# A change to a kernel

A Trainium2 kernel in raw Bass for eight cores. Each change is traced through the code before it is run; then its result is given, and at the end why.

## The inputs

From the reference program:

~~~python
kernel_name = 'mk_prb_d1_jaxref_1024_55f674'
~~~

The reference program's inputs, by name, type and shape, before any split over the cores:

~~~text
L0_attn_inputs: float32 [4, 8192, 1024]
L0_attn_W1: float32 [1024, 2048]
L0_attn_b1: float32 [2048]
L0_attn_W2: float32 [1024, 1024]
L0_attn_b2: float32 [1024]
L0_attn_conv_shared_weight: float32 [16, 15]
L0_ffn_w1: float32 [4096, 1024]
L0_ffn_conv_w: float32 [4096, 1, 3]
L0_ffn_conv_b: float32 [4096]
L0_ffn_w2: float32 [1024, 4096]
~~~

## The kernel

This version passes the check below.

~~~python
import numpy as np
import ml_dtypes
from contextlib import ExitStack
import concourse.bass as bass
import concourse.mybir as mybir
from concourse.bass_utils import run_bass_kernel_spmd
F32 = mybir.dt.float32
BF16 = mybir.dt.bfloat16
FP8 = mybir.dt.float8e4
I32 = mybir.dt.int32
Alu = mybir.AluOpType
Act = mybir.ActivationFunctionType
AX = mybir.AxisListType
D = 1024
E2 = 2048
HID = 4096
KC = 8
NH = 16
NK = 15
CORE_T = 4096
PADL = 128
HALO = 128
IN_T = PADL + CORE_T + HALO
NT = 33
NO = 32
NX = 4
TW = 143
MAGIC = 12582912.0
RSQ = 1597463007.0
WIN = 256
NW = 16
HC = 32
STEPS = NW * HC
FW = 272
FP = 288
LAG = 14
C_MX, C_S2 = 6, 8
RND0 = 12
WIDE = 36
def f1_slot(k):
    return k % 4 if k < WIDE else k % 3
def f1_free(k):
    prev = [m for m in range(max(0, k - 7), k) if f1_slot(m) == f1_slot(k)]
    return prev[-1] + 1 if prev else 0
NU = 64
RING = 8
KEPT = 16
SUM_AT = 17
QU_FROM = 18
MU_ORDER = list(range(KEPT, NU)) + [0] + list(range(1, KEPT))
QU_LOADS = [0] + list(range(KEPT, NU))
N_LOADS = NU + len(QU_LOADS)
def load_unit(n):
    return MU_ORDER[n] if n < NU else QU_LOADS[n - NU]
def load_slot(n):
    if n < NU:
        u = MU_ORDER[n]
        if 1 <= u < KEPT:
            return u - 8 if u >= 12 else 8 + u
        return n % RING
    r = n - NU
    return r % 4 if r >= 33 else r % RING
def load_count(n):
    return sum(load_slot(m) == load_slot(n) for m in range(n + 1))
def qu_load(u):
    return MU_ORDER.index(u) if 1 <= u < KEPT else NU + QU_LOADS.index(u)
def loads_after(u):
    n0 = qu_load(u)
    later = [n for n in range(n0 + 1, N_LOADS) if load_slot(n) == load_slot(n0)]
    return later[:1]
def bg_units(p):
    if 4 <= p < SUM_AT - 1:
        i = sum(mu_step(t) for t in range(4, p))
        return [("mu", u) for u in range(i, min(NU, i + mu_step(p)))]
    if QU_FROM <= p < NT:
        i = sum(qu_step(t) for t in range(QU_FROM, p))
        return [("qu", u) for u in range(i, i + qu_step(p))]
    return []
def qu_step(p):
    return 5 if p in (21, 25, 29, 31) else 4
def mu_step(p):
    return {4: 4, 15: 5}.get(p, 5 + p % 2)
def build_nc():
    nc = bass.Bass("TRN2", target_bir_lowering=False)
    ap = lambda name, shape, dt, kind: nc.dram_tensor(name, shape, dt, kind=kind).ap()
    x_h = ap("xin", [IN_T, D], F32, "ExternalInput")
    W1_h = ap("W1", [D, E2], F32, "ExternalInput")
    b1_h = ap("b1g", [128, 514], F32, "ExternalInput")
    W2_h = ap("W2", [D, D], F32, "ExternalInput")
    b2b_h = ap("b2b", [128, D], F32, "ExternalInput")
    csw_h = ap("cswr", [128, NH * NK], F32, "ExternalInput")
    w1T_h = ap("fw1t", [D, HID], F32, "ExternalInput")
    cw_h = ap("fcw", [128, HC * 3], F32, "ExternalInput")
    cb_h = ap("fcb", [128, HC], F32, "ExternalInput")
    w2T_h = ap("fw2t", [HID, D], F32, "ExternalInput")
    idb_h = ap("identb", [128, 128], BF16, "ExternalInput")
    out_h = ap("out", [CORE_T, D], F32, "ExternalOutput")
    scr_n = ap("scr_n", [(NT + 1) * 128, D], BF16, "Internal")
    scr_r = ap("scr_r", [CORE_T, D], F32, "Internal")
    scr_T = ap("scr_T", [128 * NH * TW], BF16, "Internal")
    ctx = ExitStack()
    ps = lambda name, shape, dt: ctx.enter_context(nc.psum_tensor(name, shape, dt))
    sem = lambda name: ctx.enter_context(nc.semaphore(name))
    sbk = lambda c, name, shape, dt=F32: c.enter_context(nc.sbuf_tensor(name, shape, dt))
    sb = lambda name, shape, dt=F32: sbk(ctx, name, shape, dt)
    q1 = sb("q1", [128, KC * HID], FP8)
    q2 = sb("q2", [128, HC * D], FP8)
    idb = sb("idb", [128, 128], BF16)
    idf = sb("idf", [128, 128])
    cwc = sb("cw_c", [128, HC * 3])
    cbc = sb("cb_c", [128, HC])
    qsum = sb("qsum", [128, 2 * 64])
    qsc = sb("qsc", [128, 8])
    rsp = sb("rsp", [128, 6], BF16)
    rspt = sb("rspt", [128, 4])
    onesb = sb("onesb", [128, 128], BF16)
    nTw = sb("nTw", [128, 2 * KC * FP], BF16)
    ca = ExitStack()
    sa = lambda name, shape, dt=F32: sbk(ca, name, shape, dt)
    W1s = sa("W1s", [128, KC * E2], BF16)
    xn = sa("xn", [128, D])
    xnT = sa("xnT", [128, 2 * D], BF16)
    xnb = sa("xnb", [128, D], BF16)
    nbf = sa("nbf", [128, 3 * D], BF16)
    sg = sa("sg", [128, 2 * 512])
    stg = sa("stg", [128, 4 * D])
    W2s = sa("W2s", [128, KC * D], BF16)
    convT = sa("convT", [128, KC * WIN], BF16)
    xglu = sa("xglu", [128, 5 * D], BF16)
    Tz = sa("Tz", [128, NH * TW], BF16)
    b2b = sa("b2b_c", [128, D])
    xr = sa("xr", [128, NX * D])
    rt = sa("rt", [128, 2 * D])
    brow = sa("brow", [128, 512], BF16)
    lnc = sa("lnc", [128, 4 * 24])
    ca.close()
    cf = ExitStack()
    sf = lambda name, shape, dt=F32: sbk(cf, name, shape, dt)
    tapA = sf("tapA", [128, 4 * WIN])
    y4 = sf("y4", [128, 2 * 4 * WIN])
    ab4 = sf("ab4", [128, 2 * 4 * WIN])
    mx = sf("mx", [128, 4 * WIN])
    mf = sf("mf", [128, WIN])
    srow = sf("srow", [128, WIN])
    s2b = sf("s2b", [128, 2 * WIN])
    fcol = sf("fcol", [128, 16])
    h2a = sf("h2a", [128, HC * WIN])
    h2b = sf("h2b", [128, HC * WIN])
    n2T = sf("n2T", [128, 2 * HC * 128], BF16)
    qt = sf("qt", [128, 2 * D])
    ro = sf("ro", [128, 2 * D])
    cf.close()
    h2 = [h2a, h2b]
    bk = [ps(f"bk{i}", [128, 512], F32) for i in range(6)]
    bT = ps("bT", [128, 1024], BF16)
    bC = ps("bC", [128, 512], F32)
    bTf = bT[:].bitcast(F32)
    q1f = q1[:].bitcast(F32)
    q2f = q2[:].bitcast(F32)
    land = [q1f[:, i * D:(i + 1) * D] for i in range(8)] + [q2f[:, i * D:(i + 1) * D] for i in range(8)]
    fex = rt[:, 0:240]
    fmx = rt[:, 240:256]
    b1f = rt[:, 512:1024]
    b1m = rt[:, 1024:1026]
    b1h = rt[:, 1536:1792].bitcast(BF16)
    stgb = stg[:].bitcast(BF16)
    Zs = stgb[:, 0:NH * 143]
    zrow = stgb[:, 4 * D:5 * D]
    xT2 = convT[:, 0:D]
    f1bank = [bk[0], bk[1], bk[2], bk[3]]
    f2bank = [(bk[3], bk[4]), (bk[5], bTf)]
    d_c = sem("d_filter_in")
    d_id = sem("d_identity")
    d_b1 = sem("d_b1_in")
    d_cw = sem("d_cw_consts")
    d_z = sem("d_zeros")
    d_t1 = sem("d_filter_stored")
    d_t2 = sem("d_toeplitz")
    d_w1 = [[sem(f"d_W1_{s}_{i}") for i in range(KC)] for s in range(2)]
    d_w2 = [sem(f"d_W2_{i}") for i in range(KC)]
    d_x = [sem(f"d_x{i}") for i in range(NX)]
    d_r = [sem("d_r0"), sem("d_r1")]
    d_n = [sem("d_n0"), sem("d_n1"), sem("d_n2")]
    d_bg = [sem(f"d_stage{i}") for i in range(8 + 12)]
    d_nw = [sem("d_win0"), sem("d_win1")]
    d_rl = [sem("d_resid0"), sem("d_resid1")]
    d_xa = [sem("d_x_added0"), sem("d_x_added1")]
    d_o = [sem("d_out0"), sem("d_out1")]
    p_set = sem("p_memsets")
    p_rs = sem("p_rstd")
    p_ch = sem("p_chain")
    p_q = sem("p_h_scaled")
    a_exp = sem("a_exp")
    a_w1 = sem("a_W1_cast")
    p_xb = sem("p_xn_bf16")
    a_xT = sem("a_xnT")
    a_sg = [sem("a_gate0"), sem("a_gate1")]
    a_cT = sem("a_convT")
    a_abs = sem("a_abs_sum")
    a_t = sem("a_w_scaled")
    a_q = sem("a_w_ternary")
    a_A = sem("a_tap_mid")
    a_h = sem("a_silu")
    a_ab = sem("a_abs_h")
    a_s2 = sem("a_s2b")
    v_ch = sem("v_chain")
    v_fs = sem("v_filter_shifted")
    v_f = sem("v_filter")
    v_bp = sem("v_b1_parts")
    v_id = sem("v_identity_f32")
    v_w1 = sem("v_W1_cast")
    p_w1 = sem("p_W1_cast")
    p_w2 = sem("p_W2_cast")
    v_bn = sem("v_stats")
    v_xn = sem("v_xn")
    v_n = sem("v_n_bf16")
    v_gl = [sem("v_glu0"), sem("v_glu1")]
    v_r = sem("v_attn")
    v_cl = sem("v_w_clipped")
    v_sp = sem("v_scale_split")
    v_qs = sem("v_scales")
    v_B = sem("v_tap_left")
    v_Y = sem("v_taps")
    v_m = sem("v_running_max")
    v_fo = sem("v_max_folded")
    v_sr = sem("v_scale_rows")
    v_q = sem("v_h_rounded")
    v_o = sem("v_out")
    t_x = sem("t_xnT")
    t_w = [sem("t_W1_set0"), sem("t_W1_set1")]
    t_cv = sem("t_conv")
    t_o = sem("t_W2")
    t_sc = sem("t_scale_sum")
    t_f1 = sem("t_ffn1")
    t_mx = sem("t_maxT")
    t_s2 = sem("t_scaleT")
    t_f2 = sem("t_ffn2")
    def slot_buf(i):
        if i < 4:
            return stg[:, i * D:(i + 1) * D]
        return land[i + 8] if i < 8 else land[i - 8]
    xs = lambda p: xr[:, (p % NX) * D:(p % NX + 1) * D]
    xv = lambda t: t.rearrange("p (k c) -> p k c", k=KC)
    def xnT_of(p):
        return xT2 if p == 2 else xnT[:, (p % 2) * D:(p % 2 + 1) * D]
    def w1_banks(p, s):
        return (bk[2 * p], bk[2 * p + 1]) if p < 3 else (bk[2 * s], bk[2 * s + 1])
    def conv_use(p, u):
        return 4 * ((p - 3) // 2) + u + 1
    def is_conv(p):
        return p % 2 == 1 and 3 <= p <= 33
    def is_w2(p):
        return p % 2 == 0 and 4 <= p <= 34
    def sp_n(e, p):
        e.wait_ge(v_n, p + 1)
        e.dma_start(out=scr_n[128 * (p + 1):128 * (p + 2), :],
                    in_=nbf[:, (p % 3) * D:(p % 3 + 1) * D]).then_inc(d_n[p % 3], 16)
    def sp_r(e, t):
        e.wait_ge(v_r, 2 * t + 2)
        e.dma_start(out=scr_r[t * 128:(t + 1) * 128, :], in_=rt[:, (t % 2) * D:(t % 2 + 1) * D]).then_inc(d_r[t % 2], 16)
    def sp_x(e, p):
        if p >= NX:
            e.wait_ge(v_xn, p - NX + 1)
        e.dma_start(out=xs(p), in_=x_h[PADL + 128 * p:PADL + 128 * (p + 1), :]).then_inc(d_x[p % NX], 16)
    def w1_load(e, s, kc):
        e.dma_start(out=land[s * KC + kc].rearrange("p (h c) -> p h c", h=2),
                    in_=W1_h[kc * 128:(kc + 1) * 128, :].rearrange("p (h c) -> p h c", h=2)[:, :, s * 512:(s + 1) * 512]
                    ).then_inc(d_w1[s][kc], 16)
    def sp_win(e, w):
        if w >= 2:
            e.wait_ge(t_f1, HC * (w - 1))
        nw = nTw[:, (w % 2) * KC * FP:(w % 2 + 1) * KC * FP].rearrange("p (k c) -> p k c", k=KC)
        r0 = 128 + WIN * w - 1
        e.dma_start_transpose(out=nw[:, :, 0:FW], in_=scr_n[r0:r0 + FW, :]).then_inc(d_nw[w % 2], 16)
    def sp_resid(e, t):
        if t >= 2:
            e.wait_ge(d_o[t % 2], 16 * (t // 2))
        o = (t % 2) * D
        e.dma_start(out=ro[:, o:o + D], in_=scr_r[t * 128:(t + 1) * 128, :]).then_inc(d_rl[t % 2], 16)
    def sp_out(e, t):
        e.wait_ge(v_o, 2 * t + 2)
        e.dma_start(out=out_h[t * 128:(t + 1) * 128, :], in_=ro[:, (t % 2) * D:(t % 2 + 1) * D]).then_inc(d_o[t % 2], 16)
    def w2_load(e, kc):
        if kc % 2 == 0:
            e.wait_ge(v_w1, kc // 2 + 1)
        else:
            e.wait_ge(a_w1, kc // 2 + 1)
        e.dma_start(out=land[kc], in_=W2_h[kc * 128:(kc + 1) * 128, :]).then_inc(d_w2[kc], 16)
    def sp(e):
        sp_x(e, 0)
        sp_x(e, 1)
        w1_load(e, 0, 0)
        sp_x(e, 2)
        for kc in range(2, KC, 2):
            w1_load(e, 0, kc)
        for kc in range(KC - 2):
            w1_load(e, 1, kc)
        sp_x(e, 3)
        for kc in range(KC - 2, KC):
            w1_load(e, 1, kc)
        e.wait_ge(v_f, 1)
        e.dma_start(out=scr_T.rearrange("(t c) -> t c", t=128), in_=Zs).then_inc(d_t1, 16)
        sp_x(e, 4)
        e.wait_ge(p_set, 3)
        e.dma_start(out=scr_n[120:128, :], in_=zrow[0:8, :]).then_inc(d_z, 16)
        sp_n(e, 0)
        sp_n(e, 1)
        sp_x(e, 5)
        for kc in range(4):
            w2_load(e, kc)
        sp_n(e, 2)
        sp_x(e, 6)
        e.wait_ge(d_t1, 16)
        e.dma_start(out=Tz[:, 0:NH * TW - 1],
                    in_=scr_T[0:128 * (NH * TW - 1)].rearrange("(t c) -> t c", t=128)).then_inc(d_t2, 16)
        for kc in range(4, KC):
            w2_load(e, kc)
        sp_n(e, 3)
        sp_x(e, 7)
        for p in range(3, 33):
            if is_w2(p - 1):
                sp_r(e, p - 4)
            if p + 5 < NT:
                sp_x(e, p + 5)
            if p + 1 < NT:
                sp_n(e, p + 1)
            if is_w2(p):
                sp_r(e, p - 4)
            if p in (24, 28):
                e.wait_ge(d_z, 16)
                e.wait_ge(d_n[0], 16 * 2)
                e.wait_ge(d_n[1], 16 * 2)
                e.wait_ge(d_n[2], 16 * 2)
                sp_win(e, (p - 24) // 4)
        for i in range(3):
            e.wait_ge(d_n[i], 16 * 11)
        sp_r(e, 29)
        sp_r(e, 30)
        sp_r(e, 31)
        e.wait_ge(d_r[0], 16 * 16)
        e.wait_ge(d_r[1], 16 * 16)
        sp_resid(e, 0)
        sp_resid(e, 1)
        for t in range(NO):
            if t % 2 == 0 and t // 2 + 2 < NW:
                sp_win(e, t // 2 + 2)
            sp_out(e, t)
            if t + 2 < NO:
                sp_resid(e, t + 2)
        e.wait_ge(d_o[0], 16 * 16)
        e.wait_ge(d_o[1], 16 * 16)
    def pool_rstd(e, p):
        c = (p % 4) * 24
        v, y, t = lnc[:, c + 14:c + 15], lnc[:, c + 15:c + 16], lnc[:, c + 16:c + 17]
        yi = y.bitcast(I32)
        e.wait_ge(v_bn, p + 1)
        base = 10 * p
        e.tensor_scalar(yi, v.bitcast(I32), -0.5, RSQ, Alu.mult, Alu.add).then_inc(p_ch, 1)
        for it in range(3):
            e.wait_ge(p_ch, base + 3 * it + 1)
            e.tensor_scalar(t, y, y, v, Alu.mult, Alu.mult).then_inc(p_ch, 1)
            e.wait_ge(p_ch, base + 3 * it + 2)
            e.tensor_scalar(t, t, -0.5, 1.5, Alu.mult, Alu.add).then_inc(p_ch, 1)
            e.wait_ge(p_ch, base + 3 * it + 3)
            e.tensor_tensor(y, y, t, Alu.mult).then_inc(p_ch, 1)
        e.wait_ge(p_ch, base + 10)
        e.nop().then_inc(p_rs, 1)
    def pool_xb(e, p):
        e.wait_ge(v_xn, p + 1)
        if p:
            e.wait_ge(t_x, p)
        e.tensor_copy(xnb[:], xn[:]).then_inc(p_xb, 1)
    def pool_w1(e, kc):
        e.wait_ge(d_w1[1][kc], 16)
        e.tensor_copy(W1s[:, kc * E2:(kc + 1) * E2].rearrange("p (h c) -> p h c", h=2)[:, :, 512:1024],
                      land[KC + kc].rearrange("p (h c) -> p h c", h=2)).then_inc(p_w1, 1)
    def pool_w2(e, kc):
        e.wait_ge(d_w2[kc], 16)
        e.tensor_copy(W2s[:, kc * D:(kc + 1) * D], land[kc]).then_inc(p_w2, 1)
    def pool_xr(e, t):
        e.wait_ge(d_rl[t % 2], 16 * (t // 2 + 1))
        o = (t % 2) * D
        e.dma_start(out=ro[:, o:o + D], in_=x_h[PADL + t * 128:PADL + (t + 1) * 128, :],
                    accum_op=Alu.add).then_inc(d_xa[t % 2], 16)
    def pool(e):
        e.memset(onesb[:], 1.0).then_inc(p_set, 1)
        e.memset(Zs, 0.0).then_inc(p_set, 1)
        e.memset(zrow, 0.0).then_inc(p_set, 1)
        pool_rstd(e, 0)
        pool_xb(e, 0)
        pool_rstd(e, 1)
        pool_xb(e, 1)
        pool_rstd(e, 2)
        pool_xb(e, 2)
        pool_w1(e, 0)
        pool_w1(e, 2)
        pool_w1(e, 4)
        pool_w1(e, 6)
        pool_rstd(e, 3)
        pool_xb(e, 3)
        e.dma_start(out=b2b[:], in_=b2b_h[:]).then_inc(d_cw, 16)
        e.dma_start(out=cwc[:], in_=cw_h[:]).then_inc(d_cw, 16)
        e.dma_start(out=cbc[:], in_=cb_h[:]).then_inc(d_cw, 16)
        pool_rstd(e, 4)
        pool_xb(e, 4)
        pool_rstd(e, 5)
        for kc in range(4):
            pool_w2(e, kc)
        for p in range(3, NT):
            if p + 2 < NT and p < 5:
                pool_xb(e, p + 2)
            if p == 3:
                for kc in range(4, KC):
                    pool_w2(e, kc)
            if p + 3 < NT:
                pool_rstd(e, p + 3)
            if p + 2 < NT and p >= 5:
                pool_xb(e, p + 2)
        e.wait_ge(v_r, 64)
        e.wait_ge(d_r[0], 16 * 16)
        e.wait_ge(d_r[1], 16 * 16)
        for w in range(NW):
            e.wait_ge(a_s2, w + 1)
            for c in range(8):
                ch8 = 8 * w + c
                t, hq = c // 4, c % 4
                if ch8 >= 2:
                    e.wait_ge(v_q, ch8 - 1)
                hin = h2[w % 2][:, hq * 8 * WIN:(hq + 1) * 8 * WIN].rearrange("p (h c) -> p h c", h=8)
                sv = s2b[:, (w % 2) * WIN + t * 128:(w % 2) * WIN + (t + 1) * 128]
                e.tensor_tensor(qt[:, (ch8 % 2) * D:(ch8 % 2 + 1) * D].rearrange("p (h c) -> p h c", h=8),
                                hin[:, :, t * 128:(t + 1) * 128], sv[:, None, :].to_broadcast([128, 8, 128]),
                                Alu.mult).then_inc(p_q, 1)
                if hq == 2:
                    pool_xr(e, 2 * w + t)
    def pe_tx(e, p):
        e.wait_ge(p_xb, p + 1)
        if p:
            e.wait_ge(a_xT, p)
        for kc in range(KC):
            i = e.transpose(bT[:, kc * 128:(kc + 1) * 128], xnb[:, kc * 128:(kc + 1) * 128], idb[:])
        i.then_inc(t_x, 1)
    def w1_cast_wait(e, s, kc):
        if kc % 2 == 0:
            e.wait_ge(p_w1 if s else v_w1, kc // 2 + 1)
        else:
            e.wait_ge(a_w1, 4 * s + kc // 2 + 1)
    def pe_w1(e, p, s, ks):
        g, a = w1_banks(p, s)
        xT = xnT_of(p)
        for kc in ks:
            if kc == 0:
                e.wait_ge(a_xT, p + 1)
                if p >= 3:
                    e.wait_ge(v_gl[s], p)
                    e.wait_ge(v_gl[1], p - 2)
                elif s == 1:
                    e.wait_ge(v_gl[0], p + 1)
            if p == 0:
                w1_cast_wait(e, s, kc)
            lhs = xT[:, kc * 128:(kc + 1) * 128]
            w = W1s[:, kc * E2:(kc + 1) * E2]
            first = kc == 0 and (s == 0 or p < 3)
            end = p >= 3 and s == 1 and kc == KC - 1
            e.matmul(g[:, 0:512], lhs, w[:, D + 512 * s:D + 512 * s + 512], start=first, stop=end,
                     skip_group_check=True)
            i = e.matmul(a[:, 0:512], lhs, w[:, 512 * s:512 * s + 512], start=first, stop=end,
                         skip_group_check=True)
        if p >= 3 and s == 1 and ks[-1] == KC - 1:
            i.then_inc(t_w[1], 1)
    def pe_bias_half(e, p, s):
        if p == 0 and s == 0:
            e.wait_ge(v_bp, 1)
            e.wait_ge(p_set, 1)
        g, a = w1_banks(p, s)
        for b, q in ((g, 2 + s), (a, s)):
            i = e.matmul(b[:, 0:512], onesb[32 * q:32 * q + 32, :], brow[32 * q:32 * q + 32, :],
                         start=False, stop=True, skip_group_check=True)
        i.then_inc(t_w[s], 1)
    def pe_bias(e, p):
        e.wait_ge(v_gl[1], p)
        for b, q in ((0, 2), (1, 0), (2, 3), (3, 1)):
            i = e.matmul(bk[b][:, 0:512], onesb[32 * q:32 * q + 32, :], brow[32 * q:32 * q + 32, :],
                         start=(b >= 2), stop=(b < 2), skip_group_check=True)
        i.then_inc(t_w[0], 1)
    def pe_conv(e, p, u):
        G = (p - 3) // 2
        n = conv_use(p, u)
        if n > 1:
            e.wait_ge(a_cT, n - 1)
        e.wait_ge(v_gl[u // 2], min(2 * G + 3, NT))
        if n == 1:
            e.wait_ge(d_t2, 16)
        for cc in range(2):
            for j, (tau, lo, hi, o) in enumerate(((2 * G, 7, 142, 0), (2 * G + 1, 0, 135, 121),
                                                  (2 * G + 2, 0, 7, 249), (2 * G - 1, 135, 142, 0))):
                if tau < 0:
                    continue
                for hp in range(2):
                    h = 4 * u + 2 * cc + hp
                    i = e.matmul(bC[hp * 64:(hp + 1) * 64, cc * 256 + o:cc * 256 + o + hi - lo],
                                 xglu[:, (tau % 5) * D + h * 64:(tau % 5) * D + (h + 1) * 64],
                                 Tz[:, h * TW + lo:h * TW + hi],
                                 start=(cc == 0 and j == 0), stop=True, skip_group_check=True)
        i.then_inc(t_cv, 1)
    def pe_w2(e, t):
        G = t // 2
        e.wait_ge(a_cT, 4 * G + 4)
        if t:
            e.wait_ge(v_r, 2 * t)
        else:
            e.wait_ge(v_gl[1], 3)
        for j in range(KC):
            if t == 0:
                e.wait_ge(p_w2, j + 1)
            lhs = convT[:, j * WIN + (t % 2) * 128:j * WIN + (t % 2 + 1) * 128]
            e.matmul(bk[4][:, 0:512], lhs, W2s[:, j * D:j * D + 512], start=(j == 0), stop=(j == KC - 1))
            i = e.matmul(bk[5][:, 0:512], lhs, W2s[:, j * D + 512:(j + 1) * D], start=(j == 0), stop=(j == KC - 1))
        i.then_inc(t_o, 1)
    def pe_f1(e, k):
        w, hc = k // HC, k % HC
        bank = f1bank[f1_slot(k)]
        if hc == 0:
            e.wait_ge(d_nw[w % 2], 16 * (w // 2 + 1))
        if k == 0:
            e.wait_ge(a_q, NU // 2)
            e.wait_ge(v_gl[0], NT)
            e.wait_ge(a_sg[1], NT)
        if f1_free(k):
            e.wait_ge(v_Y, f1_free(k))
        for kc in range(KC):
            o = ((w % 2) * KC + kc) * FP
            i = e.matmul(bank[:, 0:258], q1[:, kc * HID + hc * 128:kc * HID + (hc + 1) * 128],
                         nTw[:, o:o + 258], start=(kc == 0), stop=(kc == KC - 1))
        i.then_inc(t_f1, 1)
    def pe_f2(e, v):
        t, u = v // 16, v % 16
        s = t % 2
        b0, b1 = f2bank[s]
        if u == 0 and t >= 2:
            e.wait_ge(v_o, 2 * (t - 1))
        if v == 0:
            e.wait_ge(a_q, NU)
            e.wait_ge(v_gl[1], NT)
            e.wait_ge(v_r, 64)
        if u % 4 == 0:
            e.wait_ge(v_q, 4 * t + u // 4 + 1)
        for hc in (2 * u, 2 * u + 1):
            lhs = n2T[:, (s * HC + hc) * 128:(s * HC + hc + 1) * 128]
            e.matmul(b0[:, 0:512], lhs, q2[:, hc * D:hc * D + 512],
                     start=(hc == 0), stop=(hc == HC - 1))
            i = e.matmul(b1[:, 0:512], lhs, q2[:, hc * D + 512:(hc + 1) * D],
                         start=(hc == 0), stop=(hc == HC - 1))
        i.then_inc(t_f2, 1)
    def pe(e):
        e.wait_ge(d_id, 16)
        pe_tx(e, 0)
        pe_w1(e, 0, 0, range(0, 5))
        pe_tx(e, 1)
        pe_w1(e, 0, 0, range(5, KC))
        pe_bias_half(e, 0, 0)
        pe_w1(e, 1, 0, range(0, 4))
        pe_tx(e, 2)
        pe_w1(e, 1, 0, range(4, KC))
        pe_bias_half(e, 1, 0)
        pe_w1(e, 2, 0, range(0, KC))
        pe_bias_half(e, 2, 0)
        pe_w1(e, 0, 1, range(0, KC))
        pe_bias_half(e, 0, 1)
        pe_w1(e, 1, 1, range(0, KC))
        pe_bias_half(e, 1, 1)
        pe_tx(e, 3)
        pe_w1(e, 2, 1, range(0, KC))
        pe_bias_half(e, 2, 1)
        for p in range(3, NT):
            nx = p + 1 < NT
            if p % 2 == 1 and p >= 5:
                pe_w2(e, p - 4)
            if nx:
                pe_tx(e, p + 1)
            if is_conv(p) and p != SUM_AT:
                pe_conv(e, p, 0)
            if p == SUM_AT:
                e.wait_ge(v_sp, 1)
                e.wait_ge(a_cT, 4 * ((SUM_AT - 3) // 2))
                for k3 in range(3):
                    i = e.matmul(bC[:, 0:2], onesb[:], rsp[:, 2 * k3:2 * k3 + 2], start=(k3 == 0), stop=(k3 == 2))
                i.then_inc(t_sc, 1)
            pe_w1(e, p, 0, range(0, KC))
            pe_bias(e, p)
            if p == SUM_AT:
                e.wait_ge(v_qs, 1)
                pe_conv(e, p, 0)
            if is_conv(p):
                pe_conv(e, p, 1)
            if is_w2(p):
                pe_w2(e, p - 4)
            pe_w1(e, p, 1, range(0, 4))
            if is_conv(p):
                pe_conv(e, p, 2)
            pe_w1(e, p, 1, range(4, KC))
            if is_conv(p):
                pe_conv(e, p, 3)
        pe_w2(e, 29)
        for u in range(4):
            pe_conv(e, 33, u)
            pe_f1(e, u)
        pe_w2(e, 30)
        pe_f1(e, 4)
        pe_f1(e, 5)
        pe_w2(e, 31)
        for k in range(STEPS + HC + LAG):
            w, j = k // HC - 1, k % HC
            if 0 <= w < NW and j == C_MX:
                if w == 0:
                    e.wait_ge(v_id, 1)
                e.wait_ge(v_fo, w + 1)
                if w:
                    e.wait_ge(a_s2, w)
                for t in range(2):
                    i = e.transpose(bC[:, t * 128:(t + 1) * 128], mf[:, t * 128:(t + 1) * 128], idf[:])
                i.then_inc(t_mx, 1)
            if 0 <= w < NW and j == C_S2:
                e.wait_ge(v_sr, w + 1)
                for t in range(2):
                    i = e.transpose(bC[:, 256 + t * 128:256 + (t + 1) * 128], srow[:, t * 128:(t + 1) * 128], idf[:])
                i.then_inc(t_s2, 1)
            if k % 2 == 0:
                if 6 <= k < STEPS:
                    pe_f1(e, k)
                    pe_f1(e, k + 1)
                v = k - HC - LAG
                if v >= 0:
                    pe_f2(e, v)
                    pe_f2(e, v + 1)
    def bg_load(e, n):
        u = load_unit(n)
        if u < 32:
            src = w1T_h[(u // 4) * 128:(u // 4 + 1) * 128, (u % 4) * D:(u % 4 + 1) * D]
        else:
            src = w2T_h[(u - 32) * 128:(u - 31) * 128, :]
        e.dma_start(out=slot_buf(load_slot(n)), in_=src).then_inc(d_bg[load_slot(n)], 16)
    def act_mu(e, n):
        buf = slot_buf(load_slot(n))
        e.wait_ge(d_bg[load_slot(n)], 16 * load_count(n))
        u = load_unit(n)
        out = buf
        if 1 <= u < KEPT:
            out = land[0]
            e.wait_ge(a_abs, n)
        e.activation(out, buf, Act.Abs, accum_out=qsum[:, u:u + 1]).then_inc(a_abs, 1)
        m = n + RING - 1
        if n == 0:
            e.wait_ge(p_w1, KC // 2)
            e.wait_ge(a_w1, KC)
            for m in range(4, RING):
                bg_load(e, m)
        else:
            e.wait_ge(a_abs, n)
            if m == NU - KEPT + 1:
                e.wait_ge(p_w2, KC)
            if m < NU + 4:
                bg_load(e, m)
    def act_bg(e, kind, u):
        if kind == "mu":
            act_mu(e, u)
            return
        n = qu_load(u)
        buf = slot_buf(load_slot(n))
        e.wait_ge(d_bg[load_slot(n)], 16 * load_count(n))
        if u == 0:
            e.wait_ge(v_qs, 1)
        e.activation(buf, buf, Act.Copy, bias=MAGIC, scale=qsc[:, 2 + u // 32:3 + u // 32]).then_inc(a_t, 1)
        if u:
            act_bg_fin(e, u - 1)
    def act_bg_fin(e, u):
        buf = slot_buf(load_slot(qu_load(u)))
        e.wait_ge(v_cl, u + 1)
        if u < 32:
            dst = q1[:, (u // 4) * HID + (u % 4) * D:(u // 4) * HID + (u % 4 + 1) * D]
        else:
            dst = q2[:, (u - 32) * D:(u - 31) * D]
        e.activation(dst, buf, Act.Copy, bias=-MAGIC, saturate=False).then_inc(a_q, 1)
        if u >= 1:
            for n in loads_after(u - 1):
                e.wait_ge(a_q, u)
                bg_load(e, n)
    def act_xT(e, p):
        e.wait_ge(t_x, p + 1)
        if p >= 3:
            e.wait_ge(t_w[1], p - 1)
        e.activation(xnT_of(p), bT[:], Act.Copy).then_inc(a_xT, 1)
    def act_sig(e, p, s):
        e.wait_ge(t_w[s], p + 1)
        if p:
            e.wait_ge(v_gl[s], p)
        e.activation(sg[:, s * 512:(s + 1) * 512], w1_banks(p, s)[0][:, 0:512], Act.Sigmoid).then_inc(a_sg[s], 1)
    def act_cv(e, p, u):
        n = conv_use(p, u)
        e.wait_ge(t_cv, n)
        if u == 0 and n > 1:
            e.wait_ge(t_o, 2 * ((p - 3) // 2))
        e.activation(convT[:, 2 * u * WIN:(2 * u + 2) * WIN], bC[:, 0:512], Act.Copy).then_inc(a_cT, 1)
    def act_A(e, k):
        hc = k % HC
        bank = f1bank[f1_slot(k)]
        e.wait_ge(t_f1, k + 1)
        if k >= 4:
            e.wait_ge(v_Y, k - 3)
        e.activation(tapA[:, (k % 4) * WIN:(k % 4 + 1) * WIN], bank[:, 1:1 + WIN], Act.Identity,
                     bias=cbc[:, hc:hc + 1], scale=cwc[:, hc * 3 + 1:hc * 3 + 2]).then_inc(a_A, 1)
    def act_silu(e, Q):
        w, q = Q // 8, Q % 8
        e.wait_ge(v_Y, 4 * Q + 4)
        if w >= 2 and q == 0:
            e.wait_ge(p_q, 8 * (w - 1))
        if Q == 8:
            e.wait_ge(d_r[0], 16 * 16)
            e.wait_ge(d_r[1], 16 * 16)
        e.activation(h2[w % 2][:, q * 1024:(q + 1) * 1024], y4[:, (Q % 2) * 1024:(Q % 2 + 1) * 1024],
                     Act.Silu).then_inc(a_h, 1)
    def act_abs(e, Q):
        w, q = Q // 8, Q % 8
        e.wait_ge(a_h, Q + 1)
        if Q >= 2:
            e.wait_ge(v_m, 7 * ((Q - 2) // 8) + max((Q - 2) % 8, 1))
        e.activation(ab4[:, (Q % 2) * 1024:(Q % 2 + 1) * 1024], h2[w % 2][:, q * 1024:(q + 1) * 1024],
                     Act.Abs).then_inc(a_ab, 1)
    def act_w1(e, s, ks):
        for kc in ks:
            e.wait_ge(d_w1[s][kc], 16)
            e.activation(W1s[:, kc * E2:(kc + 1) * E2].rearrange("p (h c) -> p h c", h=2)[:, :, s * 512:(s + 1) * 512],
                         land[s * KC + kc].rearrange("p (h c) -> p h c", h=2), Act.Copy).then_inc(a_w1, 1)
    def act(e):
        e.dma_start(out=idb[:], in_=idb_h[:]).then_inc(d_id, 16)
        e.dma_start(out=rt[:, 512:1026], in_=b1_h[:]).then_inc(d_b1, 16)
        e.dma_start(out=fex, in_=csw_h[:]).then_inc(d_c, 16)
        for kc in range(1, KC, 2):
            w1_load(e, 0, kc)
        e.wait_ge(v_fs, 1)
        e.activation(fex, fex, Act.Exp).then_inc(a_exp, 1)
        act_w1(e, 0, (1,))
        act_xT(e, 0)
        act_w1(e, 0, (3, 5))
        act_xT(e, 1)
        act_w1(e, 0, (7,))
        act_xT(e, 2)
        act_sig(e, 0, 0)
        act_sig(e, 1, 0)
        act_w1(e, 1, (1, 3))
        act_sig(e, 2, 0)
        act_w1(e, 1, (5, 7))
        act_sig(e, 0, 1)
        act_sig(e, 1, 1)
        act_xT(e, 3)
        e.wait_ge(d_t1, 16)
        e.wait_ge(d_z, 16)
        for n in range(4):
            bg_load(e, n)
        for p in range(3, 34):
            units = bg_units(p)
            conv = is_conv(p) and p < NT
            if 1 <= p <= NT:
                act_sig(e, p - 1, 1)
            if is_conv(p - 1):
                act_cv(e, p - 1, 3)
            if conv:
                for kind, u in units[0:1]:
                    act_bg(e, kind, u)
            if p + 1 < NT:
                act_xT(e, p + 1)
            if conv:
                act_cv(e, p, 0)
                for kind, u in units[1:2]:
                    act_bg(e, kind, u)
            elif p < NT:
                for kind, u in units[0:1]:
                    act_bg(e, kind, u)
                act_sig(e, p, 0)
                for kind, u in units[1:2]:
                    act_bg(e, kind, u)
            if p < NT and conv:
                act_sig(e, p, 0)
                act_cv(e, p, 1)
                act_cv(e, p, 2)
                for kind, u in units[2:]:
                    act_bg(e, kind, u)
            else:
                for kind, u in units[2:]:
                    act_bg(e, kind, u)
            if units and units[-1] == ("qu", NU - 1):
                act_bg_fin(e, NU - 1)
        e.wait_ge(t_w[1], NT)
        e.wait_ge(v_gl[1], NT)
        for i in range(3):
            e.wait_ge(d_n[i], 16 * 11)
        for u in range(4):
            act_cv(e, 33, u)
            act_A(e, u)
        for k in range(STEPS + HC + LAG):
            w, j = k // HC - 1, k % HC
            if 4 <= k < STEPS:
                act_A(e, k)
            if k >= 4 and k % 4 == 0 and k // 4 - 1 < STEPS // 4:
                act_silu(e, k // 4 - 1)
            if k >= 4 and k % 4 == 1 and k // 4 - 1 < STEPS // 4:
                act_abs(e, k // 4 - 1)
            if 0 <= w < NW and j == C_S2:
                e.wait_ge(t_s2, w + 1)
                if w >= 2:
                    e.wait_ge(p_q, 8 * (w - 1))
                e.activation(s2b[:, (w % 2) * WIN:(w % 2 + 1) * WIN], bC[:, 256:512], Act.Copy).then_inc(a_s2, 1)
    chain = [0]
    def ch(i):
        chain[0] += 1
        i.then_inc(v_ch, 1)
    def cw(e):
        e.wait_ge(v_ch, chain[0])
    def dve_filter_shift(e):
        f3 = fex.rearrange("p (a b) -> p a b", b=NK)
        m3 = fmx.rearrange("p (a b) -> p a b", b=1)
        e.wait_ge(d_c, 16)
        ch(e.reduce_max(m3, f3, AX.X))
        cw(e)
        e.tensor_sub(f3, f3, m3.to_broadcast([128, NH, NK])).then_inc(v_fs, 1)
    def dve_filter(e):
        f3 = fex.rearrange("p (a b) -> p a b", b=NK)
        m3 = fmx.rearrange("p (a b) -> p a b", b=1)
        e.wait_ge(a_exp, 1)
        ch(e.reduce_sum(m3, f3, AX.X))
        cw(e)
        ch(e.reciprocal(fmx, fmx))
        cw(e)
        e.wait_ge(p_set, 2)
        e.tensor_mul(Zs.rearrange("p (a b) -> p a b", b=143)[:, :, 0:NK], f3,
                     m3.to_broadcast([128, NH, NK])).then_inc(v_f, 1)
    def dve_b1_parts(e):
        e.wait_ge(d_b1, 16)
        ch(e.tensor_copy(b1h, b1f))
        cw(e)
        ch(e.scalar_tensor_tensor(b1f, b1h, b1m[:, 0:1], b1f, Alu.mult, Alu.add))
        cw(e)
        ch(e.tensor_copy(b1h, b1f))
        cw(e)
        ch(e.scalar_tensor_tensor(b1f, b1h, b1m[:, 1:2], b1f, Alu.mult, Alu.add))
        cw(e)
        e.tensor_copy(brow[:], b1f).then_inc(v_bp, 1)
    def dve_w1(e, s, ks):
        for kc in ks:
            e.wait_ge(d_w1[s][kc], 16)
            e.tensor_copy(W1s[:, kc * E2:(kc + 1) * E2].rearrange("p (h c) -> p h c", h=2)[:, :, s * 512:(s + 1) * 512],
                          land[s * KC + kc].rearrange("p (h c) -> p h c", h=2)).then_inc(v_w1, 1)
    def ln_a(e, p):
        c = (p % 4) * 24
        e.wait_ge(d_x[p % NX], 16 * (p // NX + 1))
        ch(e.bn_stats(lnc[:, c:c + 6], xs(p)[:, 0:512]))
        ch(e.bn_stats(lnc[:, c + 6:c + 12], xs(p)[:, 512:1024]))
        cw(e)
        ch(e.bn_aggr(lnc[:, c + 12:c + 14], lnc[:, c:c + 12]))
        cw(e)
        e.tensor_scalar_add(lnc[:, c + 14:c + 15], lnc[:, c + 13:c + 14], 1e-5).then_inc(v_bn, 1)
    def ln_b(e, p):
        c = (p % 4) * 24
        e.wait_ge(p_rs, p + 1)
        if p:
            e.wait_ge(v_n, p)
        e.tensor_scalar(xn[:], xs(p), lnc[:, c + 12:c + 13], lnc[:, c + 15:c + 16],
                        Alu.subtract, Alu.mult).then_inc(v_xn, 1)
    def ln_q(e, p):
        c = (p % 4) * 24
        e.wait_ge(v_xn, p + 1)
        ch(e.reduce_max(lnc[:, c + 17:c + 18], xn[:], AX.X, apply_absolute_value=True))
        cw(e)
        ch(e.tensor_scalar(lnc[:, c + 18:c + 19], lnc[:, c + 17:c + 18], 1e-5, 1.0 / 127.0, Alu.max, Alu.mult))
        cw(e)
        ch(e.reciprocal(lnc[:, c + 19:c + 20], lnc[:, c + 18:c + 19]))
        cw(e)
    def ln_c(e, p):
        c = (p % 4) * 24
        e.wait_ge(p_xb, p + 1)
        ch(e.tensor_scalar(xn[:], xn[:], lnc[:, c + 19:c + 20], MAGIC, Alu.mult, Alu.add))
        cw(e)
        if p >= 3:
            e.wait_ge(d_n[p % 3], 16 * (p // 3))
        e.tensor_scalar(nbf[:, (p % 3) * D:(p % 3 + 1) * D], xn[:], MAGIC, lnc[:, c + 18:c + 19], Alu.subtract, Alu.mult).then_inc(v_n, 1)
    def dve_glu(e, p, s):
        e.wait_ge(a_sg[s], p + 1)
        n = p - 5
        if n >= 0:
            G = (n - 1) // 2 + 1 if n % 2 else n // 2
            e.wait_ge(t_cv, min(4 * G + 2 * s + 2, 64))
        e.tensor_tensor(xglu[:, (p % 5) * D + 512 * s:(p % 5) * D + 512 * s + 512],
                        w1_banks(p, s)[1][:, 0:512], sg[:, s * 512:(s + 1) * 512], Alu.mult).then_inc(v_gl[s], 1)
    def dve_r(e, t):
        e.wait_ge(t_o, t + 1)
        if t == 0:
            e.wait_ge(d_cw, 48)
            e.wait_ge(v_f, 1)
        if t >= 2:
            e.wait_ge(d_r[t % 2], 16 * (t // 2))
        r = rt[:, (t % 2) * D:(t % 2 + 1) * D]
        e.tensor_add(r[:, 0:512], bk[4][:, 0:512], b2b[:, 0:512]).then_inc(v_r, 1)
        e.tensor_add(r[:, 512:1024], bk[5][:, 0:512], b2b[:, 512:1024]).then_inc(v_r, 1)
    def dve_clip(e, kind, u):
        if kind == "mu":
            return
        buf = slot_buf(load_slot(qu_load(u)))
        e.wait_ge(a_t, u + 1)
        e.tensor_scalar(buf, buf, MAGIC + 1.0, MAGIC - 1.0, Alu.min, Alu.max).then_inc(v_cl, 1)
    def dve_scales_split(e):
        e.wait_ge(a_abs, NU)
        S = qsc[:, 0:2]
        ch(e.reduce_sum(S.rearrange("p (a b) -> p a b", b=1),
                        qsum[:, 0:64].rearrange("p (a b) -> p a b", b=32), AX.X))
        cw(e)
        ch(e.tensor_copy(rsp[:, 0:2], S))
        cw(e)
        ch(e.tensor_copy(rspt[:, 0:2], rsp[:, 0:2]))
        cw(e)
        ch(e.tensor_sub(rspt[:, 2:4], S, rspt[:, 0:2]))
        cw(e)
        ch(e.tensor_copy(rsp[:, 2:4], rspt[:, 2:4]))
        cw(e)
        ch(e.tensor_copy(rspt[:, 0:2], rsp[:, 2:4]))
        cw(e)
        ch(e.tensor_sub(rspt[:, 2:4], rspt[:, 2:4], rspt[:, 0:2]))
        cw(e)
        e.tensor_copy(rsp[:, 4:6], rspt[:, 2:4]).then_inc(v_sp, 1)
    def dve_scales(e):
        e.wait_ge(t_sc, 1)
        ch(e.tensor_scalar(qsc[:, 0:2], bC[:, 0:2], 1.0 / (HID * D), 1e-5, Alu.mult, Alu.max))
        cw(e)
        ch(e.reciprocal(qsc[:, 2:4], qsc[:, 0:2]))
        e.wait_ge(d_cw, 48)
        ch(e.tensor_scalar_mul(cwc[:], cwc[:], qsc[:, 0:1]))
        cw(e)
        e.nop().then_inc(v_qs, 1)
    def tap_bufs(k):
        return (f1bank[f1_slot(k)], (k % HC) * 3, tapA[:, (k % 4) * WIN:(k % 4 + 1) * WIN],
                y4[:, (k % 8) * WIN:(k % 8 + 1) * WIN])
    def dve_tap_left(e, k):
        bank, c, A, Y = tap_bufs(k)
        e.wait_ge(a_A, k + 1)
        e.scalar_tensor_tensor(A, bank[:, 0:WIN], cwc[:, c:c + 1], A, Alu.mult, Alu.add).then_inc(v_B, 1)
    def dve_tap_right(e, k):
        bank, c, A, Y = tap_bufs(k)
        e.wait_ge(v_B, k + 1)
        if k >= 8 and k % 4 == 0:
            e.wait_ge(a_h, k // 4 - 1)
        e.scalar_tensor_tensor(Y, bank[:, 2:2 + WIN], cwc[:, c + 2:c + 3], A,
                               Alu.mult, Alu.add).then_inc(v_Y, 1)
    def dve_max(e, Q):
        w, q = Q // 8, Q % 8
        if q == 0:
            return
        e.wait_ge(a_ab, Q + 1)
        b0, b1 = ab4[:, 0:1024], ab4[:, 1024:2048]
        if q == 1:
            if w:
                e.wait_ge(v_fo, w)
            e.tensor_max(mx[:], b0, b1).then_inc(v_m, 1)
        else:
            e.wait_ge(v_m, 7 * w + q - 1)
            e.tensor_max(mx[:], mx[:], b1 if q % 2 else b0).then_inc(v_m, 1)
    def dve_fold(e, w):
        e.wait_ge(v_m, 7 * w + 7)
        ch(e.tensor_max(mx[:, 0:512], mx[:, 0:512], mx[:, 512:1024]))
        cw(e)
        if w:
            e.wait_ge(t_mx, w)
        e.tensor_max(mf[:], mx[:, 0:256], mx[:, 256:512]).then_inc(v_fo, 1)
    def dve_s2(e, w):
        e.wait_ge(t_mx, w + 1)
        o = (w % 2) * 8
        am, c2, s2, ec = (fcol[:, o + 2 * i:o + 2 * i + 2] for i in range(4))
        ch(e.reduce_max(am.rearrange("p (a b) -> p a b", b=1),
                        bC[:, 0:256].rearrange("p (a b) -> p a b", b=128), AX.X))
        cw(e)
        ch(e.tensor_scalar(c2, am, 1e-5, 1.0 / 127.0, Alu.max, Alu.mult))
        cw(e)
        ch(e.reciprocal(s2, c2))
        cw(e)
        if w:
            e.wait_ge(t_s2, w)
        e.tensor_copy(srow[:].rearrange("p (a b) -> p a b", b=128),
                      s2.rearrange("p (a b) -> p a b", b=1).to_broadcast([128, 2, 128])).then_inc(v_sr, 1)
        if w >= 2:
            e.wait_ge(v_o, 4 * (w - 1))
        ch(e.tensor_scalar_mul(ec, c2, qsc[:, 1:2]))
    def dve_round(e, c8):
        t, hq = c8 // 4, c8 % 4
        e.wait_ge(p_q, c8 + 1)
        if t >= 2:
            e.wait_ge(t_f2, 16 * (t - 2) + 4 * (hq + 1))
        o = ((t % 2) * HC + 8 * hq) * 128
        e.tensor_scalar(n2T[:, o:o + 1024], qt[:, (c8 % 2) * D:(c8 % 2 + 1) * D], MAGIC, MAGIC,
                        Alu.add, Alu.subtract).then_inc(v_q, 1)
    def dve_out(e, t):
        w = t // 2
        e.wait_ge(t_f2, 16 * (t + 1))
        e.wait_ge(d_xa[t % 2], 16 * (t // 2 + 1))
        if t % 2 == 0:
            cw(e)
        ec = fcol[:, (w % 2) * 8 + 6 + t % 2:(w % 2) * 8 + 7 + t % 2]
        r = ro[:, (t % 2) * D:(t % 2 + 1) * D]
        b = f2bank[t % 2]
        for i in range(2):
            rr = r[:, i * 512:(i + 1) * 512]
            e.scalar_tensor_tensor(rr, b[i][:, 0:512], ec, rr, Alu.mult, Alu.add).then_inc(v_o, 1)
    def dve(e):
        ln_a(e, 0)
        dve_b1_parts(e)
        dve_filter_shift(e)
        ln_b(e, 0)
        ln_a(e, 1)
        dve_w1(e, 0, (0,))
        ln_q(e, 0)
        dve_w1(e, 0, (2,))
        ln_a(e, 2)
        ln_c(e, 0)
        ln_b(e, 1)
        dve_w1(e, 0, (4,))
        ln_q(e, 1)
        dve_filter(e)
        ln_c(e, 1)
        dve_w1(e, 0, (6,))
        ln_b(e, 2)
        ln_q(e, 2)
        dve_glu(e, 0, 0)
        ln_c(e, 2)
        dve_glu(e, 1, 0)
        dve_glu(e, 2, 0)
        ln_a(e, 3)
        dve_glu(e, 0, 1)
        ln_b(e, 3)
        ln_q(e, 3)
        ln_c(e, 3)
        ln_a(e, 4)
        dve_glu(e, 1, 1)
        ln_b(e, 4)
        ln_q(e, 4)
        ln_c(e, 4)
        ln_a(e, 5)
        e.tensor_copy(idf[:], idb[:]).then_inc(v_id, 1)
        for p in range(3, NT + 1):
            units = bg_units(p)
            dve_glu(e, p - 1, 1)
            if p + 3 < NT and p >= 5:
                ln_a(e, p + 3)
            if p == SUM_AT:
                dve_scales(e)
            for kind, u in units[0:1]:
                dve_clip(e, kind, u)
            if p % 2 == 0:
                if p < NT:
                    dve_glu(e, p, 0)
                if p + 2 < NT:
                    ln_b(e, p + 2)
                    ln_q(e, p + 2)
                if is_w2(p):
                    dve_r(e, p - 4)
                for kind, u in units[1:2]:
                    dve_clip(e, kind, u)
            else:
                if p + 2 < NT:
                    ln_b(e, p + 2)
                    ln_q(e, p + 2)
                for kind, u in units[1:2]:
                    dve_clip(e, kind, u)
                if p < NT:
                    dve_glu(e, p, 0)
                if is_w2(p - 1):
                    dve_r(e, p - 4)
            if p + 2 < NT:
                ln_c(e, p + 2)
            if p < 5:
                ln_a(e, p + 3)
            for kind, u in units[2:]:
                dve_clip(e, kind, u)
            if p == SUM_AT - 1:
                dve_scales_split(e)
        for k in range(STEPS + HC + LAG + 4):
            if k < STEPS and k % 2 == 1:
                dve_tap_left(e, k - 1)
                dve_tap_left(e, k)
                dve_tap_right(e, k - 1)
                dve_tap_right(e, k)
            if k == 4:
                dve_r(e, 30)
            if k == 6:
                dve_r(e, 31)
            if k >= 6 and (k - 6) % 4 == 0 and (k - 6) // 4 < STEPS // 4:
                dve_max(e, (k - 6) // 4)
            w, j = k // HC - 1, k % HC
            if 0 <= w < NW and j == C_MX - 3:
                dve_fold(e, w)
            if 0 <= w < NW and j == C_MX - 1:
                dve_s2(e, w)
            c8 = k - HC - RND0
            if c8 >= 0 and c8 % 4 == 0 and c8 // 4 < 8 * NW:
                dve_round(e, c8 // 4)
            t = k - HC - LAG - 17
            if t >= 0 and t % 16 == 0 and t // 16 < NO:
                dve_out(e, t // 16)
    with nc.Block() as block:
        @block.sync
        def _(e):
            sp(e)
        @block.vector
        def _(e):
            dve(e)
        @block.scalar
        def _(e):
            act(e)
        @block.gpsimd
        def _(e):
            pool(e)
        @block.tensor
        def _(e):
            pe(e)
    ctx.close()
    return nc
def prep_inputs(L0_attn_inputs, L0_attn_W1, L0_attn_b1, L0_attn_W2, L0_attn_b2,
                L0_attn_conv_shared_weight, L0_ffn_w1, L0_ffn_conv_w, L0_ffn_conv_b,
                L0_ffn_w2):
    x = np.asarray(L0_attn_inputs, dtype=np.float32)
    W1 = np.ascontiguousarray(np.asarray(L0_attn_W1, np.float32))
    b1 = np.asarray(L0_attn_b1, np.float32)
    W2 = np.ascontiguousarray(np.asarray(L0_attn_W2, np.float32))
    b2 = np.asarray(L0_attn_b2, np.float32)
    csw = np.asarray(L0_attn_conv_shared_weight, np.float32)
    fw1 = np.ascontiguousarray(np.asarray(L0_ffn_w1, np.float32))
    fcw = np.asarray(L0_ffn_conv_w, np.float32)
    fcb = np.asarray(L0_ffn_conv_b, np.float32)
    fw2 = np.ascontiguousarray(np.asarray(L0_ffn_w2, np.float32))
    b1g = np.zeros((128, 514), np.float32)
    for q in range(4):
        b1g[32 * q:32 * q + 3, 0:512] = b1.reshape(4, 512)[q]
        b1g[32 * q + 1:32 * q + 3, 512] = -1.0
        b1g[32 * q + 2, 513] = -1.0
    b2b = np.ascontiguousarray(np.broadcast_to(b2[None, :], (128, D)))
    ident = np.eye(128, dtype=np.float32).astype(ml_dtypes.bfloat16)
    def csw_rep(flip):
        c = csw if flip else csw[:, ::-1]
        return np.ascontiguousarray(np.broadcast_to(c.reshape(1, NH * NK), (128, NH * NK)))
    def cw_rep(flip):
        c = fcw[:, 0, ::-1] if flip else fcw[:, 0, :]
        return np.ascontiguousarray(c.reshape(HC, 128, 3).transpose(1, 0, 2).reshape(128, HC * 3))
    cb_rs = np.ascontiguousarray(fcb.reshape(HC, 128).T)
    fw1t = np.ascontiguousarray(fw1.T)
    fw2t = np.ascontiguousarray(fw2.T)
    in_maps = []
    for c in range(8):
        b, h = c // 2, c % 2
        xb = x[b]
        if h == 1:
            xb = xb[::-1]
        xpad = np.zeros((IN_T, D), np.float32)
        xpad[PADL:PADL + CORE_T] = xb[0:CORE_T]
        xpad[PADL + CORE_T:] = xb[CORE_T:CORE_T + HALO]
        in_maps.append({
            "xin": np.ascontiguousarray(xpad),
            "W1": W1, "b1g": b1g, "W2": W2, "b2b": b2b,
            "cswr": csw_rep(h == 1),
            "fw1t": fw1t, "fcw": cw_rep(h == 1), "fcb": cb_rs, "fw2t": fw2t,
            "identb": ident,
        })
    return in_maps
def kernel(L0_attn_inputs, L0_attn_W1, L0_attn_b1, L0_attn_W2, L0_attn_b2,
           L0_attn_conv_shared_weight, L0_ffn_w1, L0_ffn_conv_w, L0_ffn_conv_b,
           L0_ffn_w2):
    in_maps = prep_inputs(L0_attn_inputs, L0_attn_W1, L0_attn_b1, L0_attn_W2,
                          L0_attn_b2, L0_attn_conv_shared_weight, L0_ffn_w1,
                          L0_ffn_conv_w, L0_ffn_conv_b, L0_ffn_w2)
    nc = build_nc()
    res = run_bass_kernel_spmd(nc, in_maps, core_ids=list(range(8)))
    x = np.asarray(L0_attn_inputs)
    B, S, _ = x.shape
    out = np.empty((B, S, D), np.float32)
    for c in range(8):
        b, h = c // 2, c % 2
        oc = np.asarray(res.results[c]["out"])
        if h == 0:
            out[b, 0:CORE_T] = oc
        else:
            out[b, CORE_T:] = oc[::-1]
    return out
~~~

## The check

Each version is built for the chip and then run in the instruction-level simulator with its race detector on. The run must end, and the outputs must be finite and agree with the reference within bounds. A version can fail by a data race, a semaphore race, a deadlock, NaN or inf, wrong values, a read of memory that it has not written, or a refusal by the build. The simulator fills memory that was never written with NaN and refuses most reads of bytes that still belong to an earlier tile.

## Change 1, to the kernel above

~~~diff
--- before.py
+++ after.py
@@ -37,6 +37,13 @@
 C_MX, C_S2 = 6, 8
 RND0 = 12
 WIDE = 36
+HELP = (10, 38)
+def helped(k):
+    return HELP[0] <= k <= HELP[1] and k % 2 == 0
+def n_helped(k):
+    return sum(helped(m) for m in range(k + 1))
+def n_left(k):
+    return k + 1 - n_helped(k)
 def f1_slot(k):
     return k % 4 if k < WIDE else k % 3
 def f1_free(k):
@@ -149,6 +156,7 @@
     n2T = sf("n2T", [128, 2 * HC * 128], BF16)
     qt = sf("qt", [128, 2 * D])
     ro = sf("ro", [128, 2 * D])
+    tapL = sf("tapL", [128, 2 * WIN])
     cf.close()
     h2 = [h2a, h2b]
     bk = [ps(f"bk{i}", [128, 512], F32) for i in range(6)]
@@ -220,6 +228,8 @@
     v_sp = sem("v_scale_split")
     v_qs = sem("v_scales")
     v_B = sem("v_tap_left")
+    a_L = sem("a_tap_left")
+    p_L = sem("p_tap_left")
     v_Y = sem("v_taps")
     v_m = sem("v_running_max")
     v_fo = sem("v_max_folded")
@@ -377,6 +387,12 @@
     def pool_w2(e, kc):
         e.wait_ge(d_w2[kc], 16)
         e.tensor_copy(W2s[:, kc * D:(kc + 1) * D], land[kc]).then_inc(p_w2, 1)
+    def pool_left(e, k):
+        n = n_helped(k)
+        A = tapA[:, (k % 4) * WIN:(k % 4 + 1) * WIN]
+        e.wait_ge(a_A, k + 1)
+        e.wait_ge(a_L, n)
+        e.tensor_tensor(A, A, tapL[:, (n % 2) * WIN:(n % 2 + 1) * WIN], Alu.add).then_inc(p_L, 1)
     def pool_xr(e, t):
         e.wait_ge(d_rl[t % 2], 16 * (t // 2 + 1))
         o = (t % 2) * D
@@ -419,6 +435,9 @@
         e.wait_ge(v_r, 64)
         e.wait_ge(d_r[0], 16 * 16)
         e.wait_ge(d_r[1], 16 * 16)
+        for k in range(HELP[0], HELP[1] + 1):
+            if helped(k):
+                pool_left(e, k)
         for w in range(NW):
             e.wait_ge(a_s2, w + 1)
             for c in range(8):
@@ -709,6 +728,13 @@
             e.wait_ge(v_Y, k - 3)
         e.activation(tapA[:, (k % 4) * WIN:(k % 4 + 1) * WIN], bank[:, 1:1 + WIN], Act.Identity,
                      bias=cbc[:, hc:hc + 1], scale=cwc[:, hc * 3 + 1:hc * 3 + 2]).then_inc(a_A, 1)
+    def act_L(e, k):
+        hc = k % HC
+        n = n_helped(k)
+        if n > 2:
+            e.wait_ge(p_L, n - 2)
+        e.activation(tapL[:, (n % 2) * WIN:(n % 2 + 1) * WIN], f1bank[f1_slot(k)][:, 0:WIN], Act.Copy,
+                     scale=cwc[:, hc * 3:hc * 3 + 1]).then_inc(a_L, 1)
     def act_silu(e, Q):
         w, q = Q // 8, Q % 8
         e.wait_ge(v_Y, 4 * Q + 4)
@@ -801,6 +827,8 @@
             w, j = k // HC - 1, k % HC
             if 4 <= k < STEPS:
                 act_A(e, k)
+                if helped(k):
+                    act_L(e, k)
             if k >= 4 and k % 4 == 0 and k // 4 - 1 < STEPS // 4:
                 act_silu(e, k // 4 - 1)
             if k >= 4 and k % 4 == 1 and k // 4 - 1 < STEPS // 4:
@@ -944,7 +972,10 @@
         e.scalar_tensor_tensor(A, bank[:, 0:WIN], cwc[:, c:c + 1], A, Alu.mult, Alu.add).then_inc(v_B, 1)
     def dve_tap_right(e, k):
         bank, c, A, Y = tap_bufs(k)
-        e.wait_ge(v_B, k + 1)
+        if helped(k):
+            e.wait_ge(p_L, n_helped(k))
+        else:
+            e.wait_ge(v_B, n_left(k))
         if k >= 8 and k % 4 == 0:
             e.wait_ge(a_h, k // 4 - 1)
         e.scalar_tensor_tensor(Y, bank[:, 2:2 + WIN], cwc[:, c + 2:c + 3], A,
@@ -1081,7 +1112,8 @@
                 dve_scales_split(e)
         for k in range(STEPS + HC + LAG + 4):
             if k < STEPS and k % 2 == 1:
-                dve_tap_left(e, k - 1)
+                if not helped(k - 1):
+                    dve_tap_left(e, k - 1)
                 dve_tap_left(e, k)
                 dve_tap_right(e, k - 1)
                 dve_tap_right(e, k)
~~~

### Trace

1. The diff, in order.
- `HELP = (10, 38)`, `helped`, `n_helped`, `n_left`: the even k from 10 to 38, 15 of them, and running counts.
- `tapL = sf("tapL", [128, 2 * WIN])`: 512 fp32, 2048 bytes per partition, last in the `cf` stack.
- Semaphores `a_L`, `p_L`.
- `pool_left`: GpSimd adds a `tapL` half into a `tapA` slot and increments `p_L`.
- In `pool`: the 15 calls, after the `v_r` and `d_r` waits and before the `w` loop.
- `act_L`: ScalarE writes scale times `bank[:, 0:WIN]` to `tapL` and increments `a_L`.
- In `act`: the call right after `act_A(e, k)`.
- `dve_tap_right`: waits on `p_L` when helped, else on `v_B` with `n_left(k)`.
- In `dve`: `dve_tap_left(e, k - 1)` is skipped when helped.

2. Counts on `v_B`. For k = 0..9 nothing is helped, so `n_left(9)` = 10 and ten left taps have incremented. At DVE trip 11 only `dve_tap_left(11)` runs, giving 11; `n_left(11)` = 12 - 1 = 11. At trip 39 there are 40 - 15 = 25 increments and `n_left(39)` = 25. From then on both grow by one per k. Only `dve_tap_right` waits on `v_B`, so the renumbering is complete.

3. Counts on `a_L` and `p_L`. k = 10 gives n = 1, k = 12 gives n = 2, k = 24 gives n = 8, k = 38 gives n = 15. Each producer increments once per n in order, and the waits ask for exactly n. All increments of one semaphore come from one engine.

4. Is the `tapL` ring safe against itself? The half is n % 2. n = 3 (k = 14) rewrites half 1 after `e.wait_ge(p_L, n - 2)`, that is p_L >= 1, when GpSimd has read n = 1. The same holds at n = 15 with p_L >= 13. Reuse within the ring is closed by that wait.

5. `tapA`. `pool_left(k)` waits `a_A >= k + 1`, so `act_A(k)` has landed. `dve_tap_right(k)` waits p_L >= n before reading A. `act_A(k + 4)` waits `v_Y >= k + 1`, which follows the right tap. No two writers of a slot are loose.

6. PSUM. Could `act_L` meet another engine in its bank? The bank of k = 10 is slot 2, bk[2]; of k = 36 slot 0, of k = 38 slot 2. `act_A(k)` on the same queue already waited `t_f1 >= k + 1`. The DVE reads this bank only in `dve_tap_right(k)`, behind p_L, which GpSimd raises after `a_L >= n`. TensorE rewrites it behind `v_Y >= f1_free`, after the right tap. bk[3], shared with FFN2, never serves an even k here. Bank access is ordered.

7. Operand rules. `pool_left` names SBUF only; the Trainium skill's PSUM page bars GpSimd from PSUM, and none is touched. `act_L` uses `Act.Copy` with a `[128,1]` scale pointer, a form the passing `act_bg` builds with `scale=qsc[...]`. `cwc` was rescaled before `v_qs`, which ScalarE waited on at unit 0 of the "qu" pass. Legal and written.

8. Deadlock? GpSimd first needs d_r at 256 on both, so `sp_r(31)`, hence v_r = 64, issued by DVE at its trip 6. The first DVE wait on p_L is at trip 11, later. ScalarE: `act_A(14)` needs v_Y >= 11, hence p_L >= 1, hence `a_L >= 1` from ScalarE's trip 10. `act_silu(2)` at trip 12 needs v_Y >= 12, also met through p_L = 1. At the far end `pool_left(38)` precedes `a_s2 >= 1`, which ScalarE issues at trip 40, after `act_L(38)`; the DVE's first wait on `p_q` is at trip 44. No cycle.

9. Where does `tapL` lie? `ca.close()` comes before the `cf` stack opens, so the two share addresses from the same base. Offsets in `ca`: W1s 0-32768, xn to 36864, xnT to 40960, xnb to 43008, nbf to 49152, sg to 53248, stg to 69632, W2s to 86016, convT to 90112, xglu to 100352, Tz to 104928, b2b to 109024, xr to 125408, rt to 133600, brow to 134624, lnc to 135008.
Offsets in `cf`: tapA to 4096, y4 to 12288, ab4 to 20480, mx to 24576, mf to 25600, srow to 26624, s2b to 28672, fcol to 28736, h2a to 61504, h2b to 94272, n2T to 110656, qt to 118848, ro to 127040, tapL 127040 to 129088.
Space: the persistent part is about 76860 bytes; with `ca` about 211868, under the usable space of about 212,800. `cf` at 129088 stays shorter than `ca`, so the peak does not move. Without the sharing the sum would be far over, so the overlay is needed. Any small padding shifts these by tens of bytes.

10. So `tapL` covers bytes 1632 to 3680 of `rt`, all in its first slot (4096 bytes), which is used for even t. Its last user is t = 30. Half 1 of `tapL` is `rt` columns 664 to 920, half 0 columns 408 to 664.

11. Who touches that slot last? `dve_r(e, 30)` at DVE trip 4 writes it, and `sp_r(e, 30)` reads it by DMA into `scr_r`, raising `d_r[0]` to 256. Is the first `act_L` after both? At trip 10 ScalarE runs `act_A(10)`, which waits t_f1 >= 11 and v_Y >= 7. v_Y = 7 is `dve_tap_right(6)`, issued at DVE trip 7, after `dve_r(30)`; VectorE's queue is strict FIFO, so the DVE write is earlier.

12. The DMA read remains. `act_L(10)` has n = 1 and skips its p_L wait; `act_L(12)` has n = 2 and skips it too. ScalarE's own `d_r` wait is in `act_silu` under `if Q == 8`, reached at trip 36. GpSimd's `d_r` waits stand before `pool_left`, but ScalarE learns of them only through p_L: directly at n = 3, or through v_Y >= 11 at `act_A(14)`. `act_silu(2)` also carries it, but after `act_L(12)` on the queue.
Other routes: v_Y up to 9 (`act_A(12)`) contains no helped tap; `t_f1` up to 13 comes from TensorE, which waits on v_Y there and not on `d_r`; `act_silu(1)` needs v_Y 8. SP waits `d_r` itself but signals nothing that ScalarE waits on by then. The writes of n = 1 and n = 2 therefore have no order with the DMA read of `rt` slot 0. The Trainium skill's DMA page gives only the completion semaphore as ordering for a transfer.

13. Could issue time save it? SP issues `sp_r(30)` once v_r reaches 62, at DVE trip 4, and a DMA carries about 2 µs of fixed cost; ScalarE's trip 10 follows a few taps later. That is timing, not order. The other `cf` users of this area, `ro` and GpSimd's `qt`, do sit behind `d_r` waits.

14. Weighing: counts, ring, banks, operands and progress all close. The one open place is `act_L(10)` and `act_L(12)` writing `tapL` over `rt` while the store of t = 30 may still read it. It is unordered on every schedule, so the race detector is expected to report it. Wrong values in the attention residual could follow, but would come second.

Verdict before the run: it fails with a data race (chance of passing: 4 in 100).

### Result

The version failed with a data race.

~~~text
RaceCondition: Single-core race (core 0)
WRITE(tapL) without proper synchronization with prior op READ(rt) that updates d_r0 to 256, but this WRITE only waited on d_r0 >= 240. The prior op is SDMA packets on HWDGE queue of SP (qSPDynamicHW) engines 0,1,2,3,4,5,6,7,8,9,10,11,12,13,14,15 (#121 on engine 0).
Prior Instruction I-282 :  SP DMACopy out=[dt.float32@scr_r_set+3932160:[[1024, 128], [1, 1024]]] in=[dt.float32@rt_set:[[2048, 128], [1, 1024]]] queue=qSPDynamicHW mode=Copy oob_is_err=True cce_op=AluOpType.bypass single_packet=False ant_dge_precooked=True  update:S[d_r0]+=16
Current Instruction I-6046 : ACT Activation out=[dt.float32@tapL_set+256:[[512, 128], [1, 256]]] in=[dt.float32@bk2_set:[[512, 128], [1, 256]], 0, dt.float32@cw_c_set+30:[[96, 128], [1, 1]], 0] func=ActivationFunctionType.Copy  update:S[a_tap_left]++1
~~~

## Trying a fix

Step 12 found this: `act_L(10)`, n = 1, writes `tapL_set+256` over `rt` slot 0 while the SP store of t = 30 reads it, and ScalarE has only `d_r0 >= 240`. A repair needs ScalarE to wait for 256 before its first `tapL` write; that covers n = 2 too.

~~~diff
--- before.py
+++ after.py
@@ -732,4 +732,6 @@
         hc = k % HC
         n = n_helped(k)
+        if n == 1:
+            e.wait_ge(d_r[0], 16 * 16)
         if n > 2:
             e.wait_ge(p_L, n - 2)
~~~

The wait precedes the first `tapL` write on ScalarE's queue, so both halves follow the store. Count 256 is the final value of `d_r[0]`. The store of t = 30 needs only v_r = 62, from DVE trip 4, which needs no helped tap, so no cycle arises. `d_r[1]` guards bytes outside `tapL`. Space is unchanged. The remaining risks are a race that the first one hid and the separately rounded left tap; both look small. Chance of passing: 94 in 100.

The patched version passed the check.

The pass confirms that the wait for `d_r[0]` at its final count closes the reported race and hides no second fault in the simulator; the patched version was not run on a chip. It cures the fault with no more order than needed, and gives up only the overlap of ScalarE's work from `act_L(10)` on with the store. Calling the wait in `act`, just before the first `act_L`, would do as well. The forecast's "needs only v_r = 62" is false: on SP's queue `e.wait_ge(d_n[i], 16 * 11)` also stands before that store.

## Why change 1 failed

A tensor in an overlay inherits the pending readers of the bytes under it. Each engine that writes there first needs its own ordered path to the last reader's completion. In the passing kernel only `ro` reused bytes of `rt`, about its first 1632, behind SP's waits for 256; nothing reused the bytes that `tapL` takes. The Trainium skill's DMA page gives only the completion semaphore as order, so a chip could store a damaged residual (not run).

The trace in hindsight. The trace's verdict was right. Steps 9 to 12 decided it and hold: the offsets that put `tapL` over `rt`, and the search for any route by which ScalarE learns of the full count before trip 10. Step 13 leaves out the `d_n` waits before the store, as the forecast does, and it is wrong at one point: by the offsets of step 9 `qt` ends at 118848, below `rt` at 125408, so of the two buffers it names only `ro` shares bytes with `rt`. The message shows the pair for `act_L(10)` alone; the same doubt for `act_L(12)` follows from the code, and the one wait of the patched version covers both, since they stand on one queue. The pass also agrees with the counts, ring, banks and progress of steps 2 to 8. Step 13's estimate of issue time is not tested by any run.

To carry over. When a buffer is added at the end of an overlaid allocation stack, add up its bytes, find which older tensor lies there, and check that the new writer's own engine has an ordered path to the end of the last reads and writes of those bytes; for a DMA that is its full completion count.
